# A change to a kernel

A Trainium2 kernel in raw Bass. Each change is traced through the code before it is run; then its result is given, and at the end why.

## The inputs

From the reference program:

~~~python
kernel_name = 'mk_cond_seq_d2_seqx_r2_c563f6'
~~~

The reference program's inputs, by name, type and shape:

~~~text
x: float32 [8, 512, 512]
cond_2048: float32 [8, 1024]
mask_BxSx1_fk1: float32 [8, 512, 1]
mask_BxS_ff1: float32 [8, 512]
L0_cond_ln_w: float32 [512]
L0_cond_ln_b: float32 [512]
L0_cond_Wq: float32 [512, 512]
L0_cond_bq: float32 [512]
L0_cond_Wk: float32 [512, 512]
L0_cond_bk: float32 [512]
L0_cond_Wv: float32 [512, 512]
L0_cond_bv: float32 [512]
L0_cond_W_emb: float32 [1024, 1024]
L0_cond_b_emb: float32 [1024]
L0_cond_ln2_w: float32 [512]
L0_cond_ln2_b: float32 [512]
L0_cond_W_out: float32 [512, 512]
L0_cond_b_out: float32 [512]
L1_cond_norm_w: float32 [512]
L1_cond_norm_b: float32 [512]
L1_cond_q_w: float32 [512, 512]
L1_cond_q_b: float32 [512]
L1_cond_k_w: float32 [512, 512]
L1_cond_k_b: float32 [512]
L1_cond_v_w: float32 [512, 512]
L1_cond_v_b: float32 [512]
L1_cond_emb_w: float32 [1024, 1024]
L1_cond_emb_b: float32 [1024]
L1_cond_sb_norm_w: float32 [512]
L1_cond_sb_norm_b: float32 [512]
L1_cond_out_w: float32 [512, 512]
L1_cond_out_b: float32 [512]
~~~

## The kernel

This version passes the check below. Parts that the changes do not touch are left out, as marked.

~~~python
from contextlib import ExitStack
import concourse.bass as bass
from concourse import mybir
ALU = mybir.AluOpType
ACT = mybir.ActivationFunctionType
AX = mybir.AxisListType
F32 = mybir.dt.float32
FR = mybir.dt.float32r
B, T, D, TE = 8, 512, 512, 1024
NT = T // 128
NC = D // 128
EPS = 1e-5
NEG = 1000000.0
H0, H1 = 8, 16
NG = 4
RM, RX, RE = 96, 98, 100
ADD = (("dve",) * 4, ("pool",) * 4, ("pool", "dve", "pool", "dve"))
class Counter:
    def __init__(self, handle):
        self.h, self.n = handle, 0
    def add(self, k):
        self.n += k
        return (self, self.n)
class Queues:
    def __init__(self, nc, ctx):
        self.nc, self.ctx, self.sems = nc, ctx, {}
        self.q = {e: [] for e in ("pe", "act", "dve", "pool", "sp")}
        self.seen = {e: {} for e in self.q}
    def sem(self, name):
        if name not in self.sems:
            self.sems[name] = Counter(self.ctx.enter_context(self.nc.semaphore("s_" + name)))
        return self.sems[name]
    def put(self, eng, fn, waits=(), sig=None):
        need = []
        for w in flat(waits):
            if self.seen[eng].get(w[0], 0) < w[1]:
                self.seen[eng][w[0]] = w[1]
                need.append(w)
        s = self.sem(sig) if sig else None
        step = 16 if eng == "sp" else 1
        self.q[eng].append((fn, need, s, step))
        return s.add(step) if s else None
    def run(self, eng, e):
        for fn, need, s, step in self.q[eng]:
            for c, v in need:
                e.wait_ge(c.h, v)
            ins = fn(e)
            if s:
                ins.then_inc(s.h, step)
def flat(ws):
    for w in ws:
        if w is None:
            continue
        if isinstance(w, tuple):
            yield w
        else:
            yield from flat(w)
def raw32(ap):
    return ap.bitcast(F32) if ap.dtype == FR else ap
class Ring:
    def __init__(self, bufs):
        self.bufs = bufs
        self.free = [(i, []) for i in range(len(bufs))]
    def take(self):
        assert self.free, "taken again before its readers were queued"
        i, w = self.free.pop(0)
        return i, self.bufs[i], w
    def release(self, i, *ticks):
        self.free.append((i, list(ticks)))
def interleave(*gens):
    live = [[g, (b - a) / total, a] for g, total, a, b in gens if g is not None]
    while live:
        it = min(live, key=lambda x: x[2])
        try:
            it[2] += next(it[0]) * it[1]
        except StopIteration:
            live.remove(it)
def chain(*gens):
    for g in gens:
        if g is not None:
            yield from g
def cond_two_layers(nc, A, out):
    ctx = ExitStack()
    with ctx:
        Q = Queues(nc, ctx)
        put = Q.put
        def sb(name, shape, dt=F32, c=ctx):
            return c.enter_context(nc.sbuf_tensor(name, shape, dt))
        md = nc.dram_tensor("mask_scratch", [2, B, T], F32, kind="Internal").ap()
        qkd = nc.dram_tensor("stack_scratch", [2, 2, 2, 128, T], F32, kind="Internal").ap()
        x1d = nc.dram_tensor("x1_scratch", [B, T, D], F32, kind="Internal").ap()
# ... lines 92 to 96 left out
        yb = sb("yb", [128, NT, D])
        sTh = sb("sTh", [128, NC, T], FR)
        sTl = sb("sTl", [128, NC, T], FR)
        tb = sb("tb", [128, D])
        ub = sb("ub", [128, D])
        vt = Ring([sb("vt0", [128, D]), sb("vt1", [128, D])])
        wr = Ring([sb(f"wr{i}", [128, D]) for i in range(4)])
# ... lines 104 to 107 left out
        mhalf = sb("mhalf", [128, NT])
        cols = sb("cols", [128, 24])
# ... lines 110 to 112 left out
        mod = sb("mod", [128, 2, NC, B])
# ... lines 114 to 118 left out
        ve = sb("ve", [128, 2, NT])
        rs = sb("rs", [128, 2, NT])
        nm = sb("nm", [128, 2, NT])
        c0 = ExitStack()
        mB = Ring([sb("mB0", [128, T], c=c0)])
        ET = sb("ET", [128, NC, T], c=c0)
# ... lines 125 to 128 left out
        eq = sb("eq", [128, NT, D], c=c0)
# ... lines 130 to 141 left out
        yrc = sb("yrc", [128, 4], c=c0)
        c0.close()
        c1 = ctx
        Qs = [sb(f"Qs{i}", [128, 4, T], FR, c=c1) for i in range(2)]
        Ks = [sb(f"Ks{i}", [128, 4, T], FR, c=c1) for i in range(2)]
# ... lines 147 to 154 left out
        ps = [ctx.enter_context(nc.psum_tensor(f"ps{i}", [128, 512], F32)) for i in range(8)]
        work = Ring([ps[0], ps[1]])
        aux = Ring([ps[2], ps[3], ps[4]])
        aux2 = Ring([ps[5], ps[6], ps[7]])
        sbank = Ring([ps[2], ps[3]])
        tbank = Ring([ps[4], ps[5]])
        PV, DEN = ps[6], ps[7]
        t_c = put("pool", lambda e: e.memset(ones[:], 1.0), sig="ones")
        t_c0 = put("pool", lambda e: e.memset(ident[:], 0.0), sig="const")
        t_id = put("pool", lambda e: e.affine_select(out=ident[:], in_=ident[:], compare_op=ALU.not_equal,
                                                     fill=1.0, base=0, pattern=[[-1, 128]],
                                                     channel_multiplier=1), [t_c0], sig="const")
        t_mh = put("pool", lambda e: e.memset(mhalf[:], -0.5), sig="const")
        def load(name, dst, src, waits=()):
            dst, src = raw32(dst), raw32(src)
            return put("sp", lambda e: e.dma_start(dst, src), waits, sig=name)
        t_mk = load("l_mk", mk[:], A["mk"])
        t_cT = load("l_cT", cT[:], A["cT"])
        t = put("act", lambda e: e.activation(cS[:], cT[:], ACT.Tanh, scale=0.5), [t_cT], "c_tanh")
        t2 = put("dve", lambda e: e.tensor_scalar(cU[:], cT[:], 0.5, None, ALU.mult), [t_cT], "c_half")
        t_cS = put("dve", lambda e: e.scalar_tensor_tensor(out=cS[:], in0=cS[:], scalar=1.0, in1=cU[:],
                                                           op0=ALU.add, op1=ALU.mult), [t, t2], "c_silu")
        state = {"mod": [], "lnb": [], "cols": [], "bv": [], "bo": [], "bq": [], "bk": [], "w": {},
                 "lnb_use": []}
        wfree = {n: [] for n in "qkvo"}
        yfree = {"yb": [], "sT": [], "t": [], "s": []}
        stored = {}
        def prep_cols(L):
            t = load(f"l_cols{L}", cols[:, 0:16], A[f"cols{L}"], [state["cols"]])
            i, lb, lw = vt.take()
            for c in range(NC):
                tl = put("dve", lambda e, c=c: e.tensor_scalar(lb[:, c * 128:(c + 1) * 128], ident[:], 0.0,
                                                               cols[:, 4 + c:5 + c], ALU.mult, ALU.add),
                         [t, t_id, lw], "lnb_b")
            state["cols_in"], state["lnb_in"] = t, tl
            state["lnb"] = [i, lb]
            state["cols"], state["lnb_use"] = [tl], []
        def prep_cols_end():
            vt.release(state["lnb"][0], *state["lnb_use"])
        def prep_w(L, n, bk=None):
            bk = bk or work
            fold = n != "o"
            i, bank, bw = bk.take() if fold else (None, None, [])
            for kt_ in range(NC):
                j, raw, rw = wr.take()
                tr = load(f"l_w{j}", raw[:], A[f"W{n}{L}"][kt_ * 128:(kt_ + 1) * 128, :], rw)
                sc = cols[:, kt_:kt_ + 1] if fold else 1.0
                hi, lo = Wh[n][:, kt_, :], Wl[n][:, kt_, :]
                th = put("act", lambda e, a=hi, r=raw, s=sc: e.activation(a, r[:], ACT.Identity, scale=s),
                         [tr, state["cols_in"], wfree[n]], f"w_hi")
                tl = put("dve", lambda e, a=lo, h=hi, r=raw, s=sc: e.scalar_tensor_tensor(
                    out=a, in0=r[:], scalar=s, in1=h.bitcast(F32), op0=ALU.mult, op1=ALU.subtract),
                    [tr, th, state["cols_in"], wfree[n]], "w_lo")
                if fold:
                    tm = put("pe", lambda e, k=kt_, r=raw, b_=bank, lb=state["lnb"][1]: e.matmul(
                        b_[:], lb[:, k * 128:(k + 1) * 128], r[:], start=(k == 0), stop=(k == NC - 1)),
                        [tr, state["lnb_in"], bw], "w_bias")
                    wr.release(j, th, tl, tm)
                else:
                    wr.release(j, th, tl)
                yield 1.0
            wfree[n] = []
            state["w"][n] = [th, tl]
            state["cols"] += [th, tl]
            if not fold:
                tb_ = load(f"l_bo", boB[:], A[f"bo{L}"].partition_broadcast(128), [state["bo"]])
                state["bo_in"], state["bo"] = tb_, []
                return
            state["lnb_use"] += [tm]
            dst = bvB if n == "v" else bqB
            if n == "v" or (n == "q" and L == 0):
                tb_ = load(f"l_b{n}", dst[:], A[f"b{n}{L}"].partition_broadcast(128), [state["b" + n]])
                ta = put("dve", lambda e, d=dst, b_=bank: e.tensor_tensor(d[:], b_[:], d[:], ALU.add),
                         [tb_, tm], "b_row")
                bk.release(i, ta)
                state["b" + n + "_in"], state["b" + n] = ta, []
            else:
                col = bqc if n == "q" else bkc
                j, raw, rw = wr.take()
                tb_ = load(f"l_w{j}", raw[:], A[f"b{n}{L}"].partition_broadcast(128), rw)
                ta = put("dve", lambda e, r=raw, b_=bank: e.tensor_tensor(r[:], b_[:], r[:], ALU.add),
                         [tb_, tm], "b_row")
                bk.release(i, ta)
                for c in range(NC):
                    td = put("dve", lambda e, r=raw, c=c: e.tensor_tensor(
                        r[:, c * 128:(c + 1) * 128], r[:, c * 128:(c + 1) * 128], ident[:], ALU.mult),
                        [ta, t_id], "b_diag")
                tc = put("dve", lambda e, r=raw, k=col: e.tensor_reduce(
                    k[:], r[:].rearrange("p (c n) -> p c n", c=NC), AX.X, ALU.add),
                    [td, state["b" + n]], "b_col")
                wr.release(j, tc)
                state["b" + n + "_in"], state["b" + n] = tc, []
            yield 1.0
        def prep_mod(L, bk=None):
            bk = bk or work
            for half in range(2):
                i, bank, bw = bk.take()
                for k in range(8):
                    j, raw, rw = wr.take()
                    tr = load(f"l_w{j}", raw[:], A[f"We{L}"][k * 128:(k + 1) * 128, half * 512:(half + 1) * 512], rw)
                    tm = put("pe", lambda e, k=k, r=raw, b_=bank: e.matmul(
                        b_[0:B, :], cS[:, k, :], r[:], start=(k == 0), stop=(k == 7)), [tr, t_cS, bw], "e_mm")
                    wr.release(j, tm)
                    yield 0.9
                j, raw, rw = wr.take()
                tb_ = load(f"l_w{j}", raw[0:B, :], A[f"be{L}"][half * 512:(half + 1) * 512].partition_broadcast(B), rw)
                ta = put("dve", lambda e, r=raw, b_=bank: e.tensor_tensor(r[0:B, :], b_[0:B, :], r[0:B, :], ALU.add),
                         [tb_, tm], "e_row")
                bk.release(i, ta)
                i, bank, bw = bk.take()
                for c in range(NC):
                    tt = put("pe", lambda e, c=c, r=raw, b_=bank: e.transpose(
                        b_[:, c * B:(c + 1) * B], r[0:B, c * 128:(c + 1) * 128], ident[0:B, 0:B]),
                        [ta, t_id, bw], "e_tr")
                wr.release(j, tt)
                src = bank[:, 0:NC * B].rearrange("p (c b) -> p c b", c=NC)
                if half == 0:
                    t1 = put("dve", lambda e, s=src: e.tensor_scalar(mod[:, 0], s, 1.0, 0.5, ALU.add, ALU.mult),
                             [tt, state["mod"]], "e_mod")
                    bk.release(i, t1)
                else:
                    for c in range(NC):
                        t2 = put("dve", lambda e, c=c, s=src: e.tensor_scalar(
                            mod[:, 1, c, :], s[:, c, :], 0.5, None, ALU.mult), [tt, state["mod"]], "e_mod")
                    bk.release(i, t2)
                    for c in range(NC):
                        t3 = put("dve", lambda e, c=c: e.scalar_tensor_tensor(
                            out=mod[:, 1, c, :], in0=mod[:, 0, c, :], scalar=cols[:, 12 + c:13 + c],
                            in1=mod[:, 1, c, :], op0=ALU.mult, op1=ALU.add), [t1, t2, state["cols_in"]], "e_mod")
                    for c in range(NC):
                        t3 = put("dve", lambda e, c=c: e.tensor_scalar(
                            mod[:, 0, c, :], mod[:, 0, c, :], cols[:, 8 + c:9 + c], None, ALU.mult),
                            [t3, state["cols_in"]], "e_mod")
                    state["mod_in"], state["mod"] = t3, []
                    state["cols"] += [t3]
                yield 0.9
        lnpar = [0]
        lnfree = {0: [], 1: []}
        def norm(src, dst, tin, nm_, res):
            p = lnpar[0] % 2
            lnpar[0] += 1
            for t in range(NT):
                ta = put("dve", lambda e, t=t: e.bn_stats(st[:, p, t, :], src[:, t, :]), [tin[t]], "ln_st")
                yield 0.4
                tg = put("dve", lambda e, t=t: e.bn_aggr(mv[:, p, t, :], st[:, p, t, :]), [ta, lnfree[p]], "ln_mv")
            tv = put("dve", lambda e: e.tensor_scalar(ve[:, p, :], mv[:, p, :, 1], EPS, None, ALU.add), [tg], "ln_ve")
            tn = put("dve", lambda e: e.tensor_scalar(nm[:, p, :], mv[:, p, :, 0], -1.0, None, ALU.mult), [tg], "ln_nm")
            tr = put("pool", lambda e: e.tensor_tensor(rs[:, p, :], ve[:, p, :], mhalf[:], ALU.pow), [tv, t_mh], "ln_rs")
            tn = put("pool", lambda e: e.tensor_tensor(nm[:, p, :], nm[:, p, :], rs[:, p, :], ALU.mult), [tn, tr], "ln_nr")
            yield 0.2
            for t in range(NT):
                res.append(put("pool", lambda e, t=t: e.tensor_scalar(
                    dst[:, t, :], src[:, t, :], rs[:, p, t:t + 1], nm[:, p, t:t + 1], ALU.mult, ALU.add),
                    [tn], nm_))
                yield 0.3
            lnfree[p] = [res[-1]]
        def turn(bank, srcs, waits, name):
            for t, s in enumerate(srcs):
                r = put("pe", lambda e, t=t, s=s: e.transpose(bank[:, t * 128:(t + 1) * 128], s, ident[:]),
                        [waits, t_id], name)
            return r
        def product(bank, lh, ll, rh, rl, waits, name, kw=None):
            for k in range(NC):
# ... lines 318 to 322 left out
                yield r
        xs = {"free": [], "T": None}
        def xbuf(L, b):
            return xin if L == 0 or b % 2 == 0 else vf
        def load_x(L, b, waits):
            src = A["x"] if L == 0 else x1d
            xs["in", L, b] = load(f"l_x{b % 2}", xbuf(L, b)[:],
                                  src[b].rearrange("(t p) d -> p t d", p=128), waits)
        def norm_x(L, b):
            buf = xbuf(L, b)
            xs["n", L, b] = []
            yield from norm(buf, buf, [xs["in", L, b]] * NT, "xn", xs["n", L, b])
        def turn_x(L, b):
            buf = xbuf(L, b)
            xt = []
            for c in range(NC):
                i, bank, bw = work.take()
                tt = turn(bank, [buf[:, t, c * 128:(c + 1) * 128] for t in range(NT)], [xs["n", L, b], bw], "xn_tr")
                th = put("act", lambda e, c=c, b_=bank: e.copy(xTh[:, c, :], b_[:]), [tt, xs["free"]], "xT_hi")
                yield 0.3
                tl = put("dve", lambda e, c=c, b_=bank: e.tensor_tensor(
                    xTl[:, c, :], b_[:], xTh[:, c, :].bitcast(F32), ALU.subtract), [tt, th, xs["free"]], "xT_lo")
                work.release(i, th, tl)
                xt.append([th, tl])
                yield 0.5
            xs["turned", L, b] = [tt]
            xs["T"] = xt
            if L == 0 and b + 1 < B:
                load_x(0, b + 1, [tt])
        def channel_major(n, g):
            return (lambda k: Wh[n][:, k, g * 128:(g + 1) * 128], lambda k: Wl[n][:, k, g * 128:(g + 1) * 128],
                    lambda k: xTh[:, k, :], lambda k: xTl[:, k, :])
        def token_major(n, t):
            return (lambda k: xTh[:, k, t * 128:(t + 1) * 128], lambda k: xTl[:, k, t * 128:(t + 1) * 128],
                    lambda k: Wh[n][:, k, :], lambda k: Wl[n][:, k, :])
        ys = {}
        def norm_y(L, b, ty):
            ys["n"] = []
            yield from norm(yb, yb, ty, "yn", ys["n"])
        def add_bo(t):
            j, xt, tx = ys["x", t]
            ys["x", t] = (j, xt, put("pool", lambda e: e.tensor_tensor(xt[:], xt[:], boB[:], ALU.add),
                                     [tx, state["bo_in"]], "xb"))
        def silu_y(L, b):
            bk = aux2 if L == 0 else work
            ys["T"] = []
            xsrc = A["x"] if L == 0 else x1d
            for t in range(NT):
                j, xt, xw = wr.take()
                ys["x", t] = (j, xt, load(f"l_w{j}", xt[:], xsrc[b, t * 128:(t + 1) * 128, :], xw))
            for c in range(NC):
                i, bank, bw = bk.take()
                tt = turn(bank, [yb[:, t, c * 128:(c + 1) * 128] for t in range(NT)], [ys["n"], bw], "yn_tr")
                ta = put("act", lambda e, c=c, b_=bank: e.activation(
                    tb[:], b_[:], ACT.Tanh, scale=mod[:, 0, c, b:b + 1], bias=mod[:, 1, c, b:b + 1]),
                    [tt, state["mod_in"], yfree["t"]], "y_tanh")
                yield 0.3
                tu = put("dve", lambda e, c=c, b_=bank: e.tensor_scalar(
                    ub[:], b_[:], mod[:, 0, c, b:b + 1], mod[:, 1, c, b:b + 1], ALU.mult, ALU.add),
                    [tt, ta, state["mod_in"], yfree["s"]], "y_u")
                bk.release(i, ta, tu)
                tsf = put("dve", lambda e: e.scalar_tensor_tensor(out=ub[:], in0=tb[:], scalar=1.0, in1=ub[:],
                                                                 op0=ALU.add, op1=ALU.mult), [ta, tu], "y_s")
                yfree["t"] = [tsf]
                yield 0.3
                tsh = put("act", lambda e, c=c: e.copy(sTh[:, c, :], ub[:]),
                          [tsf, yfree["sT"]], "s_hi")
                tsl = put("pool", lambda e, c=c: e.tensor_tensor(sTl[:, c, :], ub[:], sTh[:, c, :].bitcast(F32),
                                                                 ALU.subtract), [tsf, tsh, yfree["sT"]], "s_lo")
                yfree["s"] = [tsl]
                ys["T"].append([tsh, tsl])
                yield 0.2
                if L == 1:
                    add_bo(c)
            yfree["yb"] = [tt]
            state["mod"] = [ta, tu]
        def out_y(L, b, tiles):
            bk = aux2 if L == 0 else work
            for t in tiles:
                if L == 0:
                    add_bo(t)
                j, xt, tx = ys["x", t]
                i, bank, bw = bk.take()
                for tm in product(bank, lambda k, t=t: sTh[:, k, t * 128:(t + 1) * 128],
                                  lambda k, t=t: sTl[:, k, t * 128:(t + 1) * 128],
                                  lambda k: Wh["o"][:, k, :], lambda k: Wl["o"][:, k, :],
                                  [state["w"]["o"], bw], "o_mm", ys["T"]):
                    yield 0.65
                to = put("dve", lambda e, x=xt, b_=bank: e.tensor_tensor(x[:], b_[:], x[:], ALU.add), [tm, tx], "o_add")
                bk.release(i, to)
                dst = x1d if L == 0 else out
                tst = load(f"st{j}", dst[b, t * 128:(t + 1) * 128, :], xt[:], [to])
                wr.release(j, tst)
                stored.setdefault((L, b), []).append(tst)
            state["bo"] = [tx]
            yfree["sT"] = [tm]
            wfree["o"] = [tm]
        f0 = {"ET": [], "E": [], "v": [], "eq": [], "A": [], "qs": {0: [], 1: []}, "ks": {0: [], 1: []}}
# ... lines 421 to 425 left out
        def load_m0(b):
            im, mrow_, mw = mB.take()
            r0["m", b] = (im, mrow_, load("l_mB", mrow_[:], A["m0"][b].partition_broadcast(128), mw))
# ... lines 429 to 516 left out
        def state0(b):
# ... lines 518 to 547 left out
            f0["Aw"] = [tl2]
        def y0(b):
            held = None
            for g in range(NC + 1):
                nxt = None
                if g < NC:
                    i, bank, bw = aux.take()
                    tt = turn(bank, [eq[:, t, g * 128:(g + 1) * 128] for t in range(NT)], [r0["eq", b], bw], "q_tr")
                    jh, ah, wh_ = qh.take()
                    jl, al, wl_ = ql.take()
                    th = put("act", lambda e, a=ah, b_=bank: e.copy(a[:], b_[:]), [tt, wh_], "qT_hi")
                    yield 0.3
                    tl = put("dve", lambda e, a=al, h=ah, b_=bank: e.tensor_tensor(
                        a[:], b_[:], h[:].bitcast(F32), ALU.subtract), [tt, th, wl_], "qT_lo")
                    aux.release(i, th, tl)
                    nxt = (g, jh, ah, jl, al, th, tl)
                    yield 0.5
                if held is not None:
                    hg, jh, ah, jl, al, th, tl = held
                    for half in range(2):
                        i, bank, bw = aux2.take()
                        def f(e, half=half, g=hg, b_=bank, ah=ah, al=al):
                            for u in range(2):
                                t = 2 * half + u
                                n, o = slice(t * 128, (t + 1) * 128), b_[:, u * 130:(u + 1) * 130]
                                e.matmul(o, ah[:, n], Ah[:, g, :], start=True, stop=False)
                                e.matmul(o, ah[:, n], Al[:, g, :], start=False, stop=False)
                                r = e.matmul(o, al[:, n], Ah[:, g, :], start=False, stop=True)
                            return r
                        tm = put("pe", f, [th, tl, r0["A", b], bw], "y_mm")
                        y3 = bank[:, 0:260].rearrange("p (u n) -> p u n", u=2)
                        tr = put("dve", lambda e, y3=y3: e.reciprocal(
                            yrc[:].rearrange("p (u h) -> p u h", u=2), y3[:, :, 128:130]),
                            [tm, f0.get("yrc", [])], "y_rc")
                        o4 = yb[:, 2 * half:2 * half + 2, hg * 128:(hg + 1) * 128]
                        ty = put("dve", lambda e, o4=o4, y3=y3: e.tensor_tensor(
                            o4.rearrange("p u (h d) -> p u h d", h=2),
                            y3[:, :, 0:128].rearrange("p u (h d) -> p u h d", h=2),
                            yrc[:].rearrange("p (u h) -> p u h", u=2).unsqueeze(3).to_broadcast([128, 2, 2, 64]),
                            ALU.mult), [tr, yfree["yb"]], "y_sc")
                        aux2.release(i, ty)
                        f0["yrc"] = [ty]
                        yield 0.45
                    qh.release(jh, tm)
                    ql.release(jl, tm)
                held = nxt
            f0["eq"] = [tt]
            f0["A"] = [tm]
            r0["y", b] = [ty] * NT
        s1 = {"stack": {0: [], 1: []}, "qsg": [], "ksg": [], "v": [], "Ps": [], "yT": [], "dT": [], "nx": {0: [], 1: []},
              "mr": [], "rd": [], "nxd": [], "pv": [], "den": []}
        r1 = {}
        mf = {}
        def begin1(after):
            im, mt_, mw = vt.take()
            mrow, mrh, mrl = mt_[0:B, :], sg["q"][0:B, 0, :], sg["q"][0:B, 1, :]
            tm_ = load("l_mr", mrow, A["m1"], mw)
            t1 = put("dve", lambda e: e.tensor_scalar(mrow, mrow, 1.0, NEG, ALU.subtract, ALU.mult), [tm_], "mr")
            t2 = put("act", lambda e: e.copy(mrh, mrow), [t1, after], "mr_hi")
            t3 = put("dve", lambda e: e.tensor_tensor(mrl, mrow, mrh.bitcast(F32), ALU.subtract),
                     [t1, t2, after], "mr_lo")
            mf["m"] = [load("l_mrs0", md[0], mrh, [t2]), load("l_mrs1", md[1], mrl, [t3])]
            s1["qsg"] = mf["m"]
            vt.release(im, t2, t3)
            for i in range(2):
                ta = put("dve", lambda e, i=i: e.memset(Qs[i][RM:RM + 32].bitcast(F32), 1.0), after, "st_set")
                tb_ = put("dve", lambda e, i=i: e.memset(Ks[i][RM:RM + 32].bitcast(F32), 1.0), after, "st_set")
                s1["stack"][i] = [ta, tb_]
            mf["after"] = after
        def v1(b, tiles=range(NT)):
            for t in tiles:
                i, bank, bw = work.take()
                for tm in product(bank, *token_major("v", t), [state["w"]["v"], bw], "v_mm", xs["T"]):
                    yield 0.65
                j, vb, vw = vt.take()
                ta = put("dve", lambda e, v=vb, b_=bank: e.tensor_tensor(v[:], b_[:], bvB[:], ALU.add),
                         [tm, state["bv_in"], vw], "v_add")
                work.release(i, ta)
                yield 0.2
                tv = put("act", lambda e, v=vb, t=t: e.activation(
                    xbuf(1, b)[:, t, :], v[:], ACT.Identity, scale=mk[:, b, t:t + 1]),
                    [ta, t_mk1, xs["turned", 1, b], mf["after"]], "v_out")
                vt.release(j, tv)
            wfree["v"] = [tm]
            r1["v", b] = [tv]
        def qk1(b, g):
            par = (4 * b + g) % 2
            for n in "qk":
                col = bqc if n == "q" else bkc
                i, bank, bw = work.take()
                for tm in product(bank, *channel_major(n, g), [state["w"][n], bw], n + "_mm", xs["T"]):
                    yield 0.65
                hi, lo = sg[n][:, 0, :], sg[n][:, 1, :]
                th = put("act", lambda e, a=hi, b_=bank, c=col: e.activation(
                    a, b_[:], ACT.Identity, bias=c[:, g:g + 1]),
                    [tm, s1[n + "sg"], mf["after"], state["b" + n + "_in"]], n + "_hi")
                yield 0.3
                tl = put("dve", lambda e, a=lo, h=hi, b_=bank, c=col: e.scalar_tensor_tensor(
                    out=a, in0=b_[:], scalar=c[:, g:g + 1], in1=h.bitcast(F32),
                    op0=ALU.add, op1=ALU.subtract), [tm, th, s1[n + "sg"], mf["after"]], n + "_lo")
                work.release(i, th, tl)
                ts = load(f"stq_{n}{par}", qkd[par, "qk".index(n)].rearrange("s p n -> p s n"), sg[n][:],
                          [th, tl, r1.get(("ld", n, par))])
                s1[n + "sg"] = [ts]
                r1[n, b, g] = ts
            if g == NG - 1:
                xs["free"] = [tm]
        def stack1(b, g):
            par = (4 * b + g) % 2
            free = [s1["stack"][par], mf["after"]]
            r1["stack", b, g] = []
            for n, S, rows in (("q", Qs[par], (0, 0, 1)), ("k", Ks[par], (0, 1, 0))):
                for r, p in enumerate(rows):
                    td = load(f"stk{n}{par}", S[32 * r:32 * r + 32, :, :],
                              qkd[par, "qk".index(n), p].rearrange("(j r) n -> r j n", r=32),
                              [r1[n, b, g], free])
                r1["ld", n, par] = [td]
                r1["stack", b, g].append(td)
            if g < 2:
                td = load(f"stm{par}", Ks[par][RM:RM + 2, :, :],
                          md[:, b, :].unsqueeze(1).to_broadcast([2, 4, T]), [mf["m"], free])
                r1["stack", b, g].append(td)
        def max1(b, g):
            par = (4 * b + g) % 2
            for j in range(4):
                for t in range(NT):
                    i, bank, bw = sbank.take()
                    tm = put("pe", lambda e, j=j, t=t, b_=bank: e.matmul(
                        b_[:], Qs[par][0:RX, j, t * 128:(t + 1) * 128], Ks[par][0:RX, j, :], start=True, stop=True),
                        [r1["stack", b, g], bw], "S")
                    tx = put("dve", lambda e, j=j, t=t, b_=bank: e.tensor_reduce(
                        nx[:, par, j * NT + t:j * NT + t + 1], b_[:], AX.X, ALU.max, negate=True),
                        [tm, s1["nx"][par], mf["after"]], "S_max")
                    sbank.release(i, tx)
                    yield 0.216
            yield 0.3
            i, bank, bw = sbank.take()
            tt = put("pe", lambda e, b_=bank: e.transpose(b_[0:16, 0:128], nx[:, par, :], ident[:]), [tx, bw], "nx_tr")
            th = put("act", lambda e, b_=bank: e.copy(nxh[:], b_[0:16, 0:128]), [tt, s1["nxd"]], "nx_hi")
            yield 0.1
            tl = put("dve", lambda e, b_=bank: e.tensor_tensor(
                nxl[:], b_[0:16, 0:128], nxh[:].bitcast(F32), ALU.subtract),
                [tt, th, s1["nxd"]], "nx_lo")
            sbank.release(i, th, tl)
            s1["nx"][par] = [tt]
            for r, src in ((RX, nxh), (RX + 1, nxl)):
                td = load(f"nxd{par}", Qs[par][r:r + 1, :, :].rearrange("p j (t n) -> p (j t) n", t=NT),
                          src[:], [th, tl, tm])
            s1["nxd"] = [td]
            r1["nx", b, g] = [td]
        def att1(b, g, after_st):
            par = (4 * b + g) % 2
            prev = None
            def pv(m, pb, te):
                def f(e, m=m, pb=pb):
                    for j in range(4):
                        h = 4 * g + j
                        r = e.matmul(PV[32 * j:32 * j + 32, :], xbuf(1, b)[:, m, h * 32:(h + 1) * 32], pb[:, j, :],
                                     start=(m == 0), stop=(m == NT - 1))
                    return r
                return put("pe", f, [te, r1["v", b], s1["pv"]], "PV")
            def add(j, m, acc, pb, pte, tk):
                eng = ADD[m - 1][j]
                return put(eng, lambda e: e.tensor_tensor(acc[:, j, :], acc[:, j, :], pb[:, j, :], ALU.add),
                           [pte[j], tk[j]], f"Ps_{eng}")
            tk = None
            for m in range(NT + 1):
                if m < NT:
                    ip, pb, pw = Pb.take()
                    te = []
                    for j in range(4):
                        i, bank, bw = tbank.take()
                        tm = put("pe", lambda e, j=j, m=m, b_=bank: e.matmul(
                            b_[:], Ks[par][0:RE, j, m * 128:(m + 1) * 128], Qs[par][0:RE, j, :], start=True, stop=True),
                            [r1["nx", b, g], bw], "ST")
                        te.append(put("act", lambda e, j=j, b_=bank, pb=pb: e.activation(
                            pb[:, j, :], b_[:], ACT.Exp), [tm, pw, mf["after"]], "P"))
                        tbank.release(i, te[-1])
                        yield 0.216
                        if m >= 2:
                            tk[j] = add(j, m - 1, pk, prev[2], prev[3], tk)
                    if m == NT - 1:
                        s1["stack"][par] = [tm]
                        if after_st is not None:
                            after_st()
                if prev is not None:
                    pm, pip, ppb, pte = prev
                    tpv = pv(pm, ppb, pte)
                    yield 1.1
                    if pm == 0:
                        ik, pk, tk = pip, ppb, [tpv] * 4
                    elif m < NT:
                        Pb.release(pip, tpv, *tk)
                if m < NT:
                    prev = (m, ip, pb, te)
            for j in range(4):
                tk[j] = add(j, NT - 1, pk, ppb, pte, tk)
            Pb.release(pip, tpv, *tk)
            iy, yT, yw = vt.take()
            tcy = put("act", lambda e: e.copy(yT[:], PV[:]), [tpv, yw], "yT")
            if g == NG - 1 and b + 2 < B:
                load_x(1, b + 2, [tpv, stored[0, b + 2]])
            r1["tail", b, g] = (iy, yT, tcy, tk, ik, pk)
        def tail1(b, g):
            iy, yT, tcy, tps, ik, pk = r1["tail", b, g]
            yield 0.2
            ta = turn(PV, [yT[:, t * 128:(t + 1) * 128] for t in range(NT)], [tcy], "y1_tr")
            vt.release(iy, ta)
            yield 0.1
            ty = put("act", lambda e: e.copy(yb[:, :, g * 128:(g + 1) * 128],
                                             PV[:].rearrange("p (t n) -> p t n", t=NT)), [ta, yfree["yb"]], "y1")
            s1["pv"] = [ty]
            yield 0.9
            def f(e):
                for j in range(4):
                    r = e.matmul(DEN[32 * j:32 * j + 32, :], sel[:, 4 - g:36 - g], pk[:, j, :],
                                 start=(g == 0), stop=(g == NG - 1))
                return r
            td = put("pe", f, [tps, s1["den"], t_sel], "den")
            Pb.release(ik, td)
            yield 1.1
            if g == NG - 1:
                idt, dT, dw = vt.take()
                tcd = put("act", lambda e: e.copy(dT[:], DEN[:]), [td, dw], "dT")
                yield 1.0
                tb_ = turn(DEN, [dT[:, t * 128:(t + 1) * 128] for t in range(NT)], [tcd], "d1_tr")
                vt.release(idt, tb_)
                tr = put("dve", lambda e: e.reciprocal(
                    rd[:].rearrange("p t g j -> p t j g"),
                    DEN[:].rearrange("p (t j l) -> p t j l", t=NT, j=4)[:, :, :, 0:4]),
                    [tb_, s1["rd"], mf["after"]], "rd")
                s1["den"] = [tr]
                ys_ = []
                for t in range(NT):
                    ys_.append(put("dve", lambda e, t=t: e.tensor_tensor(
                        yb[:, t, :].rearrange("p (h l) -> p h l", h=H1),
                        yb[:, t, :].rearrange("p (h l) -> p h l", h=H1),
                        rd[:, t, :, :].rearrange("p g j -> p (g j)").unsqueeze(2).to_broadcast([128, H1, 32]),
                        ALU.mult), [ty, tr], "y1_sc"))
                s1["rd"] = [ys_[-1]]
                yield 0.8
                yield from norm_y(1, b, ys_)
        def run(*gs):
            for _ in chain(*gs):
                pass
        load_x(0, 0, [])
        load_m0(0)
        prep_cols(0)
        interleave((chain(prep_w(0, "k"), turn_x(0, 0)), 8.2, 0, 1), (norm_x(0, 0), 3.0, 0, 0.3))
        mask_m0(0)
        for b in range(B):
            past, first = b >= 1, b == 0
            interleave((k0(b), 10.4, 0, 1), (y0(b - 1) if past else None, 6.8, 0.05, 1),
                       (norm_x(0, b + 1) if b + 1 < B else None, 3.0, 0.3, 0.9),
                       (chain(prep_w(0, "v", aux2), prep_w(0, "q", aux2)) if first else None, 10.0, 0.2, 1))
            if first:
                prep_cols_end()
            interleave((v0(b), 11.6, 0, 1), (turn_e0(b), 3.2, 0.1, 0.8),
                       (norm_y(0, b - 1, r0["y", b - 1]) if past else None, 3.0, 0, 0.8),
                       (prep_w(0, "o", aux2) if first else None, 4.0, 0, 1))
            interleave((q0(b), 11.6, 0, 1), (state0(b), 2.6, 0.35, 1),
                       (silu_y(0, b - 1) if past else None, 3.2, 0, 0.75),
                       (prep_mod(0, aux2) if first else None, 16.2, 0, 1))
            interleave((out_y(0, b - 1, range(NT)) if past else None, 10.4, 0.05, 1),
                       (turn_x(0, b + 1) if b + 1 < B else None, 3.2, 0, 0.9))
        t_mk1 = load("l_mk1", mk[:], A["mk1"], [r0["v", B - 1]])
        load_x(1, 0, [stored[0, 0], xs["turned", 0, B - 1]])
        prep_cols(1)
        interleave((chain(prep_w(1, "q"), prep_w(1, "k"), prep_w(1, "v")), 15.0, 0, 1), (y0(B - 1), 6.8, 0, 0.6),
                   (norm_x(1, 0), 3.0, 0.1, 0.5))
        prep_cols_end()
        after = list(flat([f0["A"], f0["E"], f0["v"], f0["eq"], f0["ET"], f0["yrc"], f0["ks"][0], f0["ks"][1],
                           r0["krc", B - 1], f0["Aw"], state["bq"], state["bk"]]))
        t_sel = put("pool", lambda e: e.memset(sel[:], 0.0), after, "sel")
        t_sel = put("pool", lambda e: e.memset(sel[:, 4:5], 1.0), [t_sel], "sel")
        begin1(after)
        load_x(1, 1, [stored[0, 1], after])
        interleave((chain(turn_x(1, 0), qk1(0, 0)), 9.0, 0, 1),
                   (chain(norm_y(0, B - 1, r0["y", B - 1]), silu_y(0, B - 1)), 6.2, 0, 1))
        stack1(0, 0)
        interleave((chain(v1(0), qk1(0, 1)), 15.6, 0, 1), (out_y(0, B - 1, range(NT)), 10.4, 0.2, 1))
        stack1(0, 1)
        last_psum = [w for r in (aux, aux2) for _, w in r.free]
        for r in (sbank, tbank):
            r.free = [(i, last_psum) for i in range(2)]
        s1["pv"], s1["den"] = list(last_psum), list(last_psum)
        run(max1(0, 0))
        seq = [(b, g) for b in range(B) for g in range(NG)]
        for n, (b, g) in enumerate(seq):
            nx1 = seq[n + 1] if n + 1 < len(seq) else None
            nx2 = seq[n + 2] if n + 2 < len(seq) else None
            fill, cost = [], 0.1
            if nx2:
                fill.append(qk1(*nx2))
                cost += 5.8
            if b == 0 and g < 2:
                fill += [prep_w(1, "o")] if g == 0 else [prep_mod(1)]
                cost += 4.0 if g == 0 else 16.2
            if g == 0 and b >= 1:
                fill += [silu_y(1, b - 1), out_y(1, b - 1, range(0, 1))]
                cost += 5.8
            if g == 1 and b + 1 < B:
                fill += [turn_x(1, b + 1)]
                cost += 3.2
            if g in (1, 2) and b >= 1:
                fill += [out_y(1, b - 1, range(1, 2) if g == 1 else range(2, NT))]
                cost += 2.6 * g
            if g in (2, 3) and b + 1 < B:
                fill += [v1(b + 1, range(0, 1) if g == 2 else range(1, NT))]
                cost += 2.6 if g == 2 else 7.8
            interleave((att1(b, g, (lambda: stack1(*nx2)) if nx2 else None), 7.8, 0.03, 1),
                       (tail1(*seq[n - 1]) if n else None, 2.3 if seq[n - 1][1] < NG - 1 else 7.1, 0, 0.3 if seq[n - 1][1] < NG - 1 else 0.4),
                       (norm_x(1, b + 1) if g == 0 and b + 1 < B else None, 3.0, 0.2, 0.9),
                       (max1(*nx1) if nx1 else None, 3.5, 0.1, 0.7),
                       (chain(*fill) if fill else None, cost, 0, min(1, 0.7 * cost / 5.8)))
        run(tail1(B - 1, NG - 1), silu_y(1, B - 1), out_y(1, B - 1, range(NT)))
        for j in range(4):
            c = Q.sem(f"st{j}")
            Q.q["sp"].append((lambda e: None, [(c, c.n)], None, 16))
        block = ctx.enter_context(nc.Block())
        @block.sync
        def _(e):
            Q.run("sp", e)
        @block.gpsimd
        def _(e):
            Q.run("pool", e)
        @block.scalar
        def _(e):
            Q.run("act", e)
        @block.vector
        def _(e):
            Q.run("dve", e)
        @block.tensor
        def _(e):
            Q.run("pe", e)
def kernel(**inputs):
# ... lines 884 to 888 left out
    def col(v):
        return v.reshape(NC, 128).T
    def mcol(m):
        return np.ascontiguousarray(m.reshape(B, NT, 128).transpose(2, 0, 1))
# ... lines 893 to 911 left out
    for n, v in a.items():
        v = np.ascontiguousarray(v)
        arrays["in_" + n] = v
        aps[n] = nc.dram_tensor("in_" + n, v.shape, mb.dt.from_np(v.dtype), kind="ExternalInput").ap()
    out = nc.dram_tensor("out_0", (B, T, D), mb.dt.float32, kind="ExternalOutput").ap()
# ... lines 917 to 920 left out
~~~

## The check

Each version is built for the chip and then run in the instruction-level simulator with its race detector on. The run must end, and the outputs must be finite and agree with the reference within bounds. A version can fail by a data race, a semaphore race, a deadlock, NaN or inf, wrong values, a read of memory that it has not written, or a refusal by the build. The simulator fills memory that was never written with NaN and refuses most reads of bytes that still belong to an earlier tile.

## Change 1, to the kernel above

~~~diff
--- before.py
+++ after.py
@@ -58,8 +58,8 @@
 def raw32(ap):
     return ap.bitcast(F32) if ap.dtype == FR else ap
 class Ring:
-    def __init__(self, bufs):
-        self.bufs = bufs
+    def __init__(self, bufs, name=""):
+        self.bufs, self.name = bufs, name
         self.free = [(i, []) for i in range(len(bufs))]
     def take(self):
         assert self.free, "taken again before its readers were queued"
@@ -191,13 +191,13 @@
             state["cols"], state["lnb_use"] = [tl], []
         def prep_cols_end():
             vt.release(state["lnb"][0], *state["lnb_use"])
-        def prep_w(L, n, bk=None):
-            bk = bk or work
+        def prep_w(L, n, bk=None, raws=None):
+            bk, raws = bk or work, raws or wr
             fold = n != "o"
             i, bank, bw = bk.take() if fold else (None, None, [])
             for kt_ in range(NC):
-                j, raw, rw = wr.take()
-                tr = load(f"l_w{j}", raw[:], A[f"W{n}{L}"][kt_ * 128:(kt_ + 1) * 128, :], rw)
+                j, raw, rw = raws.take()
+                tr = load(f"l_w{raws.name}{j}", raw[:], A[f"W{n}{L}"][kt_ * 128:(kt_ + 1) * 128, :], rw)
                 sc = cols[:, kt_:kt_ + 1] if fold else 1.0
                 hi, lo = Wh[n][:, kt_, :], Wl[n][:, kt_, :]
                 th = put("act", lambda e, a=hi, r=raw, s=sc: e.activation(a, r[:], ACT.Identity, scale=s),
@@ -209,9 +209,9 @@
                     tm = put("pe", lambda e, k=kt_, r=raw, b_=bank, lb=state["lnb"][1]: e.matmul(
                         b_[:], lb[:, k * 128:(k + 1) * 128], r[:], start=(k == 0), stop=(k == NC - 1)),
                         [tr, state["lnb_in"], bw], "w_bias")
-                    wr.release(j, th, tl, tm)
+                    raws.release(j, th, tl, tm)
                 else:
-                    wr.release(j, th, tl)
+                    raws.release(j, th, tl)
                 yield 1.0
             wfree[n] = []
             state["w"][n] = [th, tl]
@@ -245,9 +245,9 @@
                 wr.release(j, tc)
                 state["b" + n + "_in"], state["b" + n] = tc, []
             yield 1.0
-        def prep_mod(L, bk=None):
+        def prep_mod(L, bk=None, halves=range(2)):
             bk = bk or work
-            for half in range(2):
+            for half in halves:
                 i, bank, bw = bk.take()
                 for k in range(8):
                     j, raw, rw = wr.take()
@@ -272,6 +272,7 @@
                     t1 = put("dve", lambda e, s=src: e.tensor_scalar(mod[:, 0], s, 1.0, 0.5, ALU.add, ALU.mult),
                              [tt, state["mod"]], "e_mod")
                     bk.release(i, t1)
+                    state["mod_scale"] = t1
                 else:
                     for c in range(NC):
                         t2 = put("dve", lambda e, c=c, s=src: e.tensor_scalar(
@@ -280,7 +281,7 @@
                     for c in range(NC):
                         t3 = put("dve", lambda e, c=c: e.scalar_tensor_tensor(
                             out=mod[:, 1, c, :], in0=mod[:, 0, c, :], scalar=cols[:, 12 + c:13 + c],
-                            in1=mod[:, 1, c, :], op0=ALU.mult, op1=ALU.add), [t1, t2, state["cols_in"]], "e_mod")
+                            in1=mod[:, 1, c, :], op0=ALU.mult, op1=ALU.add), [state["mod_scale"], t2, state["cols_in"]], "e_mod")
                     for c in range(NC):
                         t3 = put("dve", lambda e, c=c: e.tensor_scalar(
                             mod[:, 0, c, :], mod[:, 0, c, :], cols[:, 8 + c:9 + c], None, ALU.mult),
@@ -290,7 +291,7 @@
                 yield 0.9
         lnpar = [0]
         lnfree = {0: [], 1: []}
-        def norm(src, dst, tin, nm_, res):
+        def norm(L, src, dst, tin, nm_, res):
             p = lnpar[0] % 2
             lnpar[0] += 1
             for t in range(NT):
@@ -303,9 +304,14 @@
             tn = put("pool", lambda e: e.tensor_tensor(nm[:, p, :], nm[:, p, :], rs[:, p, :], ALU.mult), [tn, tr], "ln_nr")
             yield 0.2
             for t in range(NT):
-                res.append(put("pool", lambda e, t=t: e.tensor_scalar(
-                    dst[:, t, :], src[:, t, :], rs[:, p, t:t + 1], nm[:, p, t:t + 1], ALU.mult, ALU.add),
-                    [tn], nm_))
+                if L == 0:
+                    res.append(put("pool", lambda e, t=t: e.tensor_scalar(
+                        dst[:, t, :], src[:, t, :], rs[:, p, t:t + 1], nm[:, p, t:t + 1], ALU.mult, ALU.add),
+                        [tn], nm_))
+                else:
+                    res.append(put("act", lambda e, t=t: e.activation(
+                        dst[:, t, :], src[:, t, :], ACT.Identity, scale=rs[:, p, t:t + 1], bias=nm[:, p, t:t + 1]),
+                        [tn], nm_))
                 yield 0.3
             lnfree[p] = [res[-1]]
         def turn(bank, srcs, waits, name):
@@ -331,7 +337,7 @@
         def norm_x(L, b):
             buf = xbuf(L, b)
             xs["n", L, b] = []
-            yield from norm(buf, buf, [xs["in", L, b]] * NT, "xn", xs["n", L, b])
+            yield from norm(L, buf, buf, [xs["in", L, b]] * NT, "xn", xs["n", L, b])
         def turn_x(L, b):
             buf = xbuf(L, b)
             xt = []
@@ -358,7 +364,7 @@
         ys = {}
         def norm_y(L, b, ty):
             ys["n"] = []
-            yield from norm(yb, yb, ty, "yn", ys["n"])
+            yield from norm(L, yb, yb, ty, "yn", ys["n"])
         def add_bo(t):
             j, xt, tx = ys["x", t]
             ys["x", t] = (j, xt, put("pool", lambda e: e.tensor_tensor(xt[:], xt[:], boB[:], ALU.add),
@@ -384,11 +390,12 @@
                 tsf = put("dve", lambda e: e.scalar_tensor_tensor(out=ub[:], in0=tb[:], scalar=1.0, in1=ub[:],
                                                                  op0=ALU.add, op1=ALU.mult), [ta, tu], "y_s")
                 yfree["t"] = [tsf]
-                yield 0.3
+                yield 0.2
                 tsh = put("act", lambda e, c=c: e.copy(sTh[:, c, :], ub[:]),
                           [tsf, yfree["sT"]], "s_hi")
-                tsl = put("pool", lambda e, c=c: e.tensor_tensor(sTl[:, c, :], ub[:], sTh[:, c, :].bitcast(F32),
-                                                                 ALU.subtract), [tsf, tsh, yfree["sT"]], "s_lo")
+                yield 0.1
+                tsl = put("dve" if L == 0 else "pool", lambda e, c=c: e.tensor_tensor(sTl[:, c, :], ub[:], sTh[:, c, :].bitcast(F32),
+                                                                 ALU.subtract), [tsf, tsh, yfree["sT"]], f"s_lo{L}")
                 yfree["s"] = [tsl]
                 ys["T"].append([tsh, tsl])
                 yield 0.2
@@ -609,9 +616,11 @@
             mf["m"] = [load("l_mrs0", md[0], mrh, [t2]), load("l_mrs1", md[1], mrl, [t3])]
             s1["qsg"] = mf["m"]
             vt.release(im, t2, t3)
+            prev = t_sel
             for i in range(2):
-                ta = put("dve", lambda e, i=i: e.memset(Qs[i][RM:RM + 32].bitcast(F32), 1.0), after, "st_set")
-                tb_ = put("dve", lambda e, i=i: e.memset(Ks[i][RM:RM + 32].bitcast(F32), 1.0), after, "st_set")
+                ta = put("pool", lambda e, i=i: e.memset(Qs[i][RM:RM + 32].bitcast(F32), 1.0), [after, prev], "st_set")
+                tb_ = prev = put("pool", lambda e, i=i: e.memset(Ks[i][RM:RM + 32].bitcast(F32), 1.0),
+                                 [after, ta], "st_set")
                 s1["stack"][i] = [ta, tb_]
             mf["after"] = after
         def v1(b, tiles=range(NT)):
@@ -784,12 +793,18 @@
                         yb[:, t, :].rearrange("p (h l) -> p h l", h=H1),
                         rd[:, t, :, :].rearrange("p g j -> p (g j)").unsqueeze(2).to_broadcast([128, H1, 32]),
                         ALU.mult), [ty, tr], "y1_sc"))
+                    yield 0.4
                 s1["rd"] = [ys_[-1]]
-                yield 0.8
                 yield from norm_y(1, b, ys_)
         def run(*gs):
             for _ in chain(*gs):
                 pass
+        spare = Ring([ET[:, c, :] for c in range(NC)], "x")
+        def first_w1():
+            load_x(1, 0, [stored[0, 0], xs["turned", 0, B - 1]])
+            spare.free = [(i, f0["ET"]) for i, _ in spare.free]
+            prep_cols(1)
+            yield from chain(prep_w(1, "q", None, spare), prep_w(1, "k", None, spare))
         load_x(0, 0, [])
         load_m0(0)
         prep_cols(0)
@@ -809,14 +824,12 @@
                        (silu_y(0, b - 1) if past else None, 3.2, 0, 0.75),
                        (prep_mod(0, aux2) if first else None, 16.2, 0, 1))
             interleave((out_y(0, b - 1, range(NT)) if past else None, 10.4, 0.05, 1),
-                       (turn_x(0, b + 1) if b + 1 < B else None, 3.2, 0, 0.9))
+                       (turn_x(0, b + 1) if b + 1 < B else first_w1(), 3.2 if b + 1 < B else 10.0, 0, 0.9),
+                       (norm_x(1, 0) if b + 1 == B else None, 3.0, 0.4, 1))
         t_mk1 = load("l_mk1", mk[:], A["mk1"], [r0["v", B - 1]])
-        load_x(1, 0, [stored[0, 0], xs["turned", 0, B - 1]])
-        prep_cols(1)
-        interleave((chain(prep_w(1, "q"), prep_w(1, "k"), prep_w(1, "v")), 15.0, 0, 1), (y0(B - 1), 6.8, 0, 0.6),
-                   (norm_x(1, 0), 3.0, 0.1, 0.5))
+        interleave((prep_w(1, "v", None, spare), 5.0, 0, 0.9), (y0(B - 1), 6.8, 0, 1))
         prep_cols_end()
-        after = list(flat([f0["A"], f0["E"], f0["v"], f0["eq"], f0["ET"], f0["yrc"], f0["ks"][0], f0["ks"][1],
+        after = list(flat([[w for _, w in spare.free], f0["A"], f0["E"], f0["v"], f0["eq"], f0["ET"], f0["yrc"], f0["ks"][0], f0["ks"][1],
                            r0["krc", B - 1], f0["Aw"], state["bq"], state["bk"]]))
         t_sel = put("pool", lambda e: e.memset(sel[:], 0.0), after, "sel")
         t_sel = put("pool", lambda e: e.memset(sel[:, 4:5], 1.0), [t_sel], "sel")
@@ -840,23 +853,23 @@
             if nx2:
                 fill.append(qk1(*nx2))
                 cost += 5.8
-            if b == 0 and g < 2:
-                fill += [prep_w(1, "o")] if g == 0 else [prep_mod(1)]
-                cost += 4.0 if g == 0 else 16.2
+            if b == 0 and g < 3:
+                fill += [prep_w(1, "o") if g == 0 else prep_mod(1, None, [g - 1])]
+                cost += 4.0 if g == 0 else 8.1
             if g == 0 and b >= 1:
-                fill += [silu_y(1, b - 1), out_y(1, b - 1, range(0, 1))]
-                cost += 5.8
+                fill += [silu_y(1, b - 1)]
+                cost += 3.2
             if g == 1 and b + 1 < B:
                 fill += [turn_x(1, b + 1)]
                 cost += 3.2
             if g in (1, 2) and b >= 1:
-                fill += [out_y(1, b - 1, range(1, 2) if g == 1 else range(2, NT))]
-                cost += 2.6 * g
+                fill += [out_y(1, b - 1, range(2 * g - 2, 2 * g))]
+                cost += 5.2
             if g in (2, 3) and b + 1 < B:
                 fill += [v1(b + 1, range(0, 1) if g == 2 else range(1, NT))]
                 cost += 2.6 if g == 2 else 7.8
             interleave((att1(b, g, (lambda: stack1(*nx2)) if nx2 else None), 7.8, 0.03, 1),
-                       (tail1(*seq[n - 1]) if n else None, 2.3 if seq[n - 1][1] < NG - 1 else 7.1, 0, 0.3 if seq[n - 1][1] < NG - 1 else 0.4),
+                       (tail1(*seq[n - 1]) if n else None, 2.3 if seq[n - 1][1] < NG - 1 else 7.9, 0, 0.3 if seq[n - 1][1] < NG - 1 else 0.4),
                        (norm_x(1, b + 1) if g == 0 and b + 1 < B else None, 3.0, 0.2, 0.9),
                        (max1(*nx1) if nx1 else None, 3.5, 0.1, 0.7),
                        (chain(*fill) if fill else None, cost, 0, min(1, 0.7 * cost / 5.8)))
~~~

### Trace

1. Hunks in order.
- `Ring` gains `name`. `prep_w` takes raw slots from `raws` and signals `l_w{raws.name}{j}`, so `l_wx0..3` are new semaphores.
- `prep_mod` gains `halves`; `t1` is kept in `state["mod_scale"]`.
- `norm` gains `L`. The apply step stays on pool for L=0 and moves to act (`activation` Identity, scale `rs`, bias `nm`) for L=1. The signal name `nm_` ("xn" or "yn") is the same for both.
- `norm_x` and `norm_y` pass `L`.
- `silu_y`: `tsl` goes to dve for L=0 and stays on pool for L=1, on semaphores `s_lo0` and `s_lo1`.
- `begin1`: the `Qs`/`Ks` memsets move from dve to pool, chained through `prev`.
- `tail1`: yields move.
- New ring `spare` over `ET[:, c, :]`; `first_w1` loads x1 batch 0 into `xin` and prepares the q and k weights of layer 1.
- Last L0 trip runs `first_w1` with `norm_x(1, 0)`; `prep_w(1,"v")` uses `spare`; `after` gains the `spare` ticks.
- L1 loop: `prep_mod(1)` is split over g=1,2; `out_y` tiles go 0-1 at g=1 and 2-3 at g=2.

2. How ticks are counted. `put` returns `s.add(step)`, a count in Python call order, and `run` does `ins.then_inc(s.h, step)` on the queue's engine. A tick names one instruction if all increments of its semaphore come in that order. The Trainium skill, Trainium Architecture — The Big Picture, says engines run in parallel and are ordered only by semaphores. Question: do "xn" and "yn" now have two incrementing engines with no order between them?

3. Semaphore "xn".
- `norm_x(0, 0..7)` gives pool ticks 1..32; `norm_x(0, 7)` (29..32) is queued in trip b=6.
- `turn_x(0, 7)` waits on `xs["n", 0, 7]`, up to xn>=32, on PE, and sets `xs["turned", 0, 7] = [tt]`.
- `first_w1` does `load_x(1, 0, [stored[0, 0], xs["turned", 0, B - 1]])`.
- `norm_x(1, 0)` runs `bn_stats` on `[tin[t]]`, that load, then `tg`, `tv`/`tn`, pool `tn`, then act ticks 33..36 waiting `[tn]`.
Tick 33 therefore follows completion of tick 32 through a chain of waits. From 33 on only act increments "xn".

4. Semaphore "yn".
- `norm_y(0, 0..7)` gives pool ticks 1..32; the last is queued after `begin1(after)`.
- `silu_y(0, 7)` turns `yb` on PE with `[ys["n"], bw]` (yn>=32) and sets `yfree["yb"] = [tt]`.
- `tail1(0, g)` writes `yb` on act with `[ta, yfree["yb"]]`; at g=3 `y1_sc` waits `[ty, tr]`; `norm_y(1, 0)` waits `ys_`.
Act tick 33 descends from pool tick 32, so no wait can be met by a different increment.

5. The act apply reads `src`, `rs`, `nm` and waits only `[tn]`. `tn` (pool) waits `[tn, tr]`; those wait `tg` of t=3, whose `ln_st` tick is the fourth dve increment, so all four `bn_stats` reads are complete before the in-place write. `lnfree[p] = [res[-1]]` is now an act tick. The next `tg` on parity p waits it, and `tv`, `tn`, `tr` descend from `tg`, which protects `rs` and `nm`. Operands are fp32 SBUF with [128,1] pointers, the form used at `y_tanh`. The four act writes hit disjoint tiles `dst[:, t, :]`. Whether `vf` is declared fp32 or float32r is left out.

6. Last L0 interleave, start points: `first_w1` 0, `out_y` 0.05, `norm_x(1,0)` 0.4. `first_w1` runs first, so `xs["in", 1, 0]` exists before `norm_x` reads it.
- `xbuf(1,0)` is `xin`; the load waits the transposes of batch 7, its last readers shown.
- `prep_cols(1)` loads `cols[:, 0:16]` after `state["cols"]`, which holds `th, tl` of every `prep_w(0,*)` and `t3` of `prep_mod(0)`. `vt.take()` needs a free slot; `vt` use in `k0`, `v0` and `q0` is left out.
- `Wh["q"]`, `Wh["k"]` writes wait `wfree[n]`; `q0(7)` and `k0(7)` are already queued, and their `wfree` lines are left out.
- `work`: q takes one bank and releases it at `ta`, then k takes one. `out_y(0)` uses `aux2`, so no double take arises.

7. Ring `spare`. `ET[:, c, :]` is [128, 512] fp32, the shape of a `wr` slot. The first four loads wait `f0["ET"]`, the free tick after batch 7's last user; its setter is left out. Later loads wait `th, tl, tm`. `flat` handles `[f0["ET"]]`-style lists. Slots 0..3 serve q, then k, then v; each `l_wx{j}` has one DMA in flight, reaching 16, 32, 48. `y0(7)` reads `eq`, not `ET`. `ET` belongs to `c0`, whose bytes `c1` buffers reuse; `after` now holds the final `th, tl, tm` of all four slots, and the `c1` writes shown wait `after`.

8. Ring `wr` in the last L0 trip. `silu_y(0, 6)` holds all four slots for `xt`. `prep_w(1,"q")` takes the `else` branch, `j, raw, rw = wr.take()`, so the assert in `take` is a risk. Progress run, with `first_w1` at 0.09 per yield and `out_y` at 0.65·0.95/10.4 = 0.0594 per yield (four yields per tile, from `for k in range(NC)`):
- F 0→0.09; O 0.05→0.109; F→0.18; O→0.169→0.228; F→0.27; O→0.2875; F→0.36 (fourth kt yield).
- O at 0.2875 is the minimum: it resumes, queues `o_add` and the store, runs `wr.release(j, tst)`, then yields in tile 1.
- F at 0.36 then takes the freed slot.
For k the take comes at 0.81; O released tile 1 at 0.525 and q returned its slot. The assert holds. The bias load waits the store tick `tst`, so `xt` is not overwritten early, and that store sits earlier on the sp queue.

9. Memsets on pool. `t_sel` is assigned before `begin1(after)` is called, so the closure read succeeds. Each memset waits `after` and its predecessor; "st_set" has pool alone as incrementer. Partitions 96..127 of an SBUF tile written as fp32 are legal for GpSimd. `stack1` waits `s1["stack"][par]`; `max1` and the row-98/99 loads descend from it. The waits in `after` are on instructions queued earlier, so no cycle forms.

10. `silu_y`. `tsl` reads `ub` and `sTh` after `[tsf, tsh]`; the next `tu` waits `yfree["s"] = [tsl]`, an explicit same-engine wait. Both inputs start at partition 0. `s_lo0` and `s_lo1` each have one engine.

11. L1 schedule.
- b=0: half 0 at g=1 waits `state["mod"]` from `silu_y(0,7)`; half 1 at g=2 waits `mod_scale` and sets `mod_in` before `silu_y(1,0)` at (1,0). `wr` is free throughout b=0.
- (b≥1, g=0): the fill has cost 9.1 and end 1. `qk1` yields 5.8, so `silu_y` starts at 0.64. `tail1` ends at 0.4; its yields total 2.3+1.0+1.6+3.0 = 7.9, matching the constant, so `ys["n"]` is complete.
- `yb` rewrite in `tail1(b,0)` at g=1 waits the fresh `yfree["yb"]`. `out_y` covers 0..3, freeing `wr` before the next `silu_y`.

12. Weighing. No certain fault appears in the printed lines. The riskiest new access is the DMA into `ET`, closed by `spare.free = [(i, f0["ET"]) ...]` and by the `spare` ticks in `after`; next is the shared "xn"/"yn" count, closed by the chains of steps 3 and 4. The remaining risk lies in the left-out setters. The forecast is a pass.

Verdict before the run: it passes the check (chance of passing: 62 in 100).

### Result

The version failed with a data race.

~~~text
RaceCondition: Serialization hazard (Pool instruction with Q7 core 0 writing SBUF partitions 96-111 then Pool instruction with Q7 core 6 writing SBUF partitions 96-111): the earlier instruction is Pool instruction #167 and engine Pool is only synchronized with Pool instructions through #166 when the current instruction issues; two Q7 cores both reading, or both writing, the same 16 SBUF partitions at the same time can corrupt data and hang the Pool engine (seen on trn2 hardware). Make the Pool engine wait for the earlier instruction's completion before it issues the current one.
Earlier instruction:
I-1619 :  PL Memset wait:S[s_st_set]>=3 out=[dt.float32@Ks1_set+196608:[[2048, 32], [1, 2048]]] mode=Const constant=1065353216  update:S[s_st_set]++1
Current instruction:
I-1621 :  PL TensorTensor wait:S[s_ln_ve]>=17 out=[dt.float32@rs_set:[[8, 128], [1, 4]]] in=[dt.float32@ve_set:[[8, 128], [1, 4]], dt.float32@mhalf_set:[[4, 128], [1, 4]]] op=AluOpType.pow  update:S[s_ln_rs]++1
~~~

## Trying a fix

The message sets Pool #167, the `Ks1` memset that waits `s_st_set`>=3 and so is the fourth, against the `rs` power that waits `s_ln_ve`>=17. Pool is synchronized only through #166. `begin1` now puts `Ks[i][RM:RM + 32]` on pool. Cores count from the operand's start partition, so core 0 writes 96-111 there; in the power over 128 partitions, core 6 writes them. `prev` orders each memset after its predecessor, but nothing waits for the last. The next Pool instruction, `tr` of `norm_y(0, 7)`, waits only `tv`. A repair can make Pool wait for the fourth tick before anything later. Placing that wait directly after the loop covers whichever Pool work follows and leaves the memsets on pool. No other printed Pool operand starts away from partition 0.

~~~diff
--- before.py
+++ after.py
@@ -623,4 +623,5 @@
                                  [after, ta], "st_set")
                 s1["stack"][i] = [ta, tb_]
+            put("pool", lambda e: None, [prev])
             mf["after"] = after
         def v1(b, tiles=range(NT)):
~~~

The new entry emits only `wait_ge` for `st_set` 4 on Pool, ahead of every later Pool instruction; `run` accepts a function that returns nothing when `s` is empty. No count changes, and the memset awaited stands earlier in the same queue, so no cycle arises. The remaining risk is a fault later in layer 1 that the first one hid, in act's normalization or the left-out setters around `ET`. The printed chains there hold, so a pass is likely. Chance of passing: 80 in 100.

The patched version passed the check.

The run confirms that one bare wait on Pool after the loop clears the reported pair and that no other fault shows under the check; the patched version was not run on a chip. The patch cures the fault: Pool now waits for the last memset's completion. It gives up only the overlap of later Pool work with that memset's end, and the memsets stay on pool. No other printed place needs it. The try's "nothing waits for the last" holds for Pool alone: the loads of `stack1(0, 1)` on sp wait for that memset through `s1["stack"]`, which does not order the next Pool instruction.

## Why change 1 failed

Two Q7 cores must not both read, or both write, the same 16 SBUF partitions at once, even in different tensors: the message gives this rule, and the Trainium skill, GPSIMD Engine Reference, agrees that consecutive Pool instructions are no barrier between cores. Before the change the memsets ran on dve. On trn2 such a meeting has been seen to corrupt data and hang the engine; whether the two meet depends on timing.

The trace in hindsight. Step 9 went wrong. It noted "Each memset waits `after` and its predecessor" and called partitions 96..127 "legal for GpSimd", then followed only users of the same bytes (`stack1`, `max1`). It assumed that a later Pool instruction on another tensor needs no order, and did not look for the Pool instruction after the last `tb_`.

The printed code gave the sign: `prev = t_sel`, `[after, prev]` and `[after, ta]` chain memsets on different tensors, which share no bytes, so the chain was likely there to keep Pool instructions apart. It has an entry wait and no exit wait. The four memsets all start at partition 96, so the same core serves the same partitions in each; for this hazard the waits between them are not needed, and those at the entry and the exit are. The patched version adds that exit wait.

Step 12's "No certain fault appears in the printed lines" falls with it, and so does its placing of the remaining risk in the left-out setters: both instructions of the reported pair are printed. The counts of steps 3, 4, 8 and 11 hold on recount. The trace named no second fault.

To carry over. When an instruction is moved onto the Pool queue, compare the start partitions of its operands with those of the Pool instructions before and after it. Where the starts differ so that two cores would both read, or both write, the same 16 partitions, a completion wait or an explicit drain must separate the two instructions, even where they touch different tensors. Waits inside the moved block do not order its last instruction before the Pool work that follows.
